# A change to a kernel

A Trainium2 kernel in Tile. Each change is traced through the code before it is run; then its result is given, and at the end why.

## The kernel

This version passes the check below.

~~~python
from contextlib import ExitStack
import concourse.bass as bass
import concourse.tile as tile
from concourse import mybir
from concourse.bass import ts
from concourse.masks import make_identity
from concourse._compat import with_exitstack
F32 = mybir.dt.float32
I32 = mybir.dt.int32
AF = mybir.ActivationFunctionType
ALU = mybir.AluOpType
AX = mybir.AxisListType
PSUM = bass.MemoryType.PSUM
P = 128
N_HEAD = 16
N_KV = 4
REP = N_HEAD // N_KV
HD = 16
PAD = 32
ROW_POS = 0
ROW_MAX = 1
ROW_HEAD = 16
EPS = 1e-5
MASKED = -3.0e38
LEAD = 10
MANUAL = {
    mybir.EngineType.PE,
    mybir.EngineType.DVE,
    mybir.EngineType.Activation,
    mybir.EngineType.Pool,
}
def alibi_slopes():
    start = 2.0 ** (-(2.0 ** (-(4 - 3))))
    return [start * start**i for i in range(N_KV)]
@with_exitstack
def attn_moe_postln_kernel(
    ctx: ExitStack,
    tc: tile.TileContext,
    x: bass.AP,
    Wq: bass.AP,
    Wk: bass.AP,
    Wv: bass.AP,
    Wo: bass.AP,
    router_w: bass.AP,
    gate_up: bass.AP,
    down: bass.AP,
    sh_gate: bass.AP,
    sh_up: bass.AP,
    sh_down: bass.AP,
    out: bass.AP,
):
    nc = tc.nc
    B, T, C = x.shape
    E, _, F2 = gate_up.shape
    FF = F2 // 2
    KC = C // P
    FC = FF // P
    QT = T // P
    NTT = B * QT
    TB = 512
    TPB = TB // P
    HALF = N_KV // 2
    NS = NTT + E - 1
    ROW = C + 4
    scale = 1.0 / HD**0.5
    x_t = x.flatten_outer_dims().rearrange("(n p) c -> p n c", p=P)
    out_t = out.flatten_outer_dims().rearrange("(n p) c -> p n c", p=P)
    const = ctx.enter_context(tc.tile_pool(name="const", bufs=1))
    stat = ctx.enter_context(tc.tile_pool(name="stat", bufs=4))
    attn_scope = ExitStack()
    acon = attn_scope.enter_context(tc.tile_pool(name="acon", bufs=1))
    xs = const.tile([P, NTT, C], F32, tag="xs", name="xs")
    wq_raw = acon.tile([P, KC, C], F32, tag="wq_raw", name="wq_raw")
    wk_raw = acon.tile([P, KC, N_KV * HD], F32, tag="wk_raw", name="wk_raw")
    wv_sb = acon.tile([P, KC, N_KV * HD], F32, tag="wv", name="wv_sb")
    wo_sb = acon.tile([P, KC, C], F32, tag="wo", name="wo_sb")
    rw_raw = acon.tile([E, C], F32, tag="rw_raw", name="rw_raw")
    nc.sync.dma_start(out=xs[:, 0:4, :], in_=x_t[:, 0:4, :])
    nc.scalar.dma_start(out=wk_raw, in_=Wk.rearrange("(c p) n -> p c n", p=P))
    nc.scalar.dma_start(out=wq_raw, in_=Wq.rearrange("(c p) n -> p c n", p=P))
    nc.scalar.dma_start(out=wv_sb, in_=Wv.rearrange("(c p) n -> p c n", p=P))
    for i in range(4, NTT, 4):
        nc.sync.dma_start(out=xs[:, i : i + 4, :], in_=x_t[:, i : i + 4, :])
    nc.sync.dma_start(out=wo_sb, in_=Wo.rearrange("(c p) n -> p c n", p=P))
    nc.sync.dma_start(out=rw_raw, in_=router_w)
    sh_gu = const.tile([P, KC, F2], F32, tag="sh_gu", name="sh_gu")
    sh_d = const.tile([P, FC, C], F32, tag="sh_d", name="sh_d")
    nc.sync.dma_start(out=sh_gu[:, :, :FF], in_=sh_gate.rearrange("(c p) f -> p c f", p=P))
    nc.sync.dma_start(out=sh_gu[:, :, FF:], in_=sh_up.rearrange("(c p) f -> p c f", p=P))
    nc.sync.dma_start(out=sh_d, in_=sh_down.rearrange("(c p) n -> p c n", p=P))
    ident = const.tile([P, P], F32, tag="ident", name="ident")
    make_identity(nc, ident)
    neg_half = const.tile([P, 1], F32, tag="neg_half", name="neg_half")
    nc.gpsimd.memset(neg_half, -0.5)
    wq_pad = acon.tile([P, KC, REP, N_KV, PAD], F32, tag="wq_pad", name="wq_pad")
    wk_pad = acon.tile([P, KC, N_KV, PAD], F32, tag="wk_pad", name="wk_pad")
    nc.vector.memset(wk_pad, 0.0)
    nc.vector.memset(wq_pad, 0.0)
    for c in range(KC):
        nc.vector.tensor_copy(
            wk_pad[:, c, :, ROW_HEAD : ROW_HEAD + HD],
            wk_raw[:, c, :].rearrange("p (g d) -> p g d", d=HD),
        )
        for g in range(N_KV):
            nc.vector.tensor_scalar_mul(
                wq_pad[:, c, :, g, ROW_HEAD : ROW_HEAD + HD],
                wq_raw[:, c, g * REP * HD : (g + 1) * REP * HD].rearrange(
                    "p (r d) -> p r d", d=HD
                ),
                scale,
            )
    rowsel = acon.tile([P, 2], F32, tag="rowsel", name="rowsel")
    qbias = acon.tile([P, 1], F32, tag="qbias", name="qbias")
    slopes = acon.tile([P, N_KV], F32, tag="slopes", name="slopes")
    nc.vector.tensor_reduce(rowsel[:, 0:1], ident[:, ROW_POS::PAD], AX.X, ALU.add)
    nc.vector.tensor_reduce(rowsel[:, 1:2], ident[:, ROW_MAX::PAD], AX.X, ALU.add)
    for g, slope in enumerate(alibi_slopes()):
        nc.vector.tensor_scalar_mul(
            slopes[:, g : g + 1], ident[:, g * PAD + ROW_POS : g * PAD + ROW_POS + 1], slope
        )
    nc.vector.tensor_reduce(qbias, slopes, AX.X, ALU.add)
    kaug = acon.tile([P, T], F32, tag="kaug", name="kaug")
    nc.gpsimd.iota(
        kaug, [[1, T]], base=0, channel_multiplier=0, allow_small_or_imprecise_dtypes=True
    )
    nc.vector.tensor_scalar(kaug, kaug, rowsel[:, 0:1], rowsel[:, 1:2], ALU.mult, ALU.add)
    mnegs = []
    for i in range(2):
        m = acon.tile([P, REP, N_KV, PAD], F32, tag=f"mneg{i}", name=f"mneg{i}")
        nc.gpsimd.memset(m, 0.0)
        mnegs.append(m)
    vs = []
    for b in range(B):
        v = acon.tile([P, QT, N_KV, PAD], F32, tag=f"v{b}", name=f"v_{b}")
        nc.gpsimd.memset(v, 0.0)
        nc.gpsimd.memset(v[:, :, :, HD : HD + 1], 1.0)
        vs.append(v)
    iota_e = const.tile([P, E], F32, tag="iota_e", name="iota_e")
    nc.gpsimd.iota(
        iota_e, [[1, E]], base=0, channel_multiplier=0, allow_small_or_imprecise_dtypes=True
    )
    x1T = const.tile([P, KC, NTT * P], F32, tag="x1T", name="x1T")
    rwT = acon.tile([P, KC, E], F32, tag="rwT", name="rwT")
    logits = const.tile([P, NTT, E], F32, tag="logits", name="logits")
    slot_x = tc.dram_tile([NS * P, ROW], F32, name="slot_x")
    slot_z = tc.dram_tile([NS * P, C], F32, name="slot_z")
    empty = acon.tile([P, ROW], F32, tag="empty", name="empty")
    nc.gpsimd.memset(empty, 0.0)
    nc.gpsimd.memset(empty[:, C : C + 1].bitcast(I32), NTT * P)
    nc.sync.dma_start(
        out=slot_x.rearrange("(n p) c -> p n c", p=P),
        in_=empty.unsqueeze(1).broadcast_to([P, NS, ROW]),
    )
    nc.sync.dma_start(
        out=slot_z.rearrange("(n p) c -> p n c", p=P),
        in_=empty[:, :C].unsqueeze(1).broadcast_to([P, NS, C]),
    )
    def layernorm(t):
        st = stat.tile([P, nc.vector.BN_STATS_DIM], F32, tag="bn", name="bn")
        mv = stat.tile([P, nc.vector.BN_AGGR_DIM], F32, tag="mv", name="mv")
        rstd = stat.tile([P, 1], F32, tag="rstd", name="rstd")
        nc.vector.bn_stats(st, t)
        nc.vector.bn_aggr(mv, st)
        nc.vector.tensor_scalar_add(rstd, mv[:, 1:2], EPS)
        nc.gpsimd.tensor_tensor(rstd, rstd, neg_half, ALU.pow)
        return lambda: nc.vector.tensor_scalar(
            t, t, mv[:, 0:1], rstd, ALU.subtract, ALU.mult
        )
    with (
        tc.tile_pool(name="xT", bufs=1) as xTp,
        tc.tile_pool(name="qk", bufs=2) as qkp,
        tc.tile_pool(name="probT", bufs=4) as ptp,
        tc.tile_pool(name="rowmax", bufs=2) as mp,
        tc.tile_pool(name="y", bufs=2) as yp,
        tc.tile_pool(name="ps_st", bufs=3, space=PSUM) as ps_st,
        tc.tile_pool(name="ps_y", bufs=1, space=PSUM) as ps_y,
        tc.tile_pool(name="ps_m", bufs=1, space=PSUM) as ps_m,
        tc.manual_schedule(engines=MANUAL),
    ):
        qT, kT, xT = {}, {}, {}
        def pj_tile(name):
            return ps_m.tile([P, 512], F32, tag="m", name=name)
        def turn_x(b, c, i):
            if b not in xT:
                xT[b] = xTp.tile([P, KC, T], F32, tag="xT", name=f"xT_{b}")
                kT[b] = qkp.tile([P, T], F32, tag="kT", name=f"kT_{b}")
                qT[b] = qkp.tile([P, REP, T], F32, tag="qT", name=f"qT_{b}")
            tp = pj_tile("xtp")
            for j in range(4):
                nc.tensor.transpose(tp[:, ts(j, P)], xs[:, b * QT + i + j, ts(c, P)], ident)
            nc.scalar.copy(xT[b][:, c, i * P : (i + 4) * P], tp)
        def project(dst, b, w, cols):
            for c in range(KC):
                nc.tensor.matmul(
                    dst, lhsT=w(c), rhs=xT[b][:, c, cols], start=(c == 0), stop=(c == KC - 1)
                )
        def wq_of(r):
            return lambda c: wq_pad[:, c, r].rearrange("p g d -> p (g d)")
        def wk_of(c):
            return wk_pad[:, c].rearrange("p g d -> p (g d)")
        def do_k(b, i, n):
            cols = slice(i * P, (i + n) * P)
            pj = pj_tile("kpj")[:, : n * P]
            project(pj, b, wk_of, cols)
            nc.vector.tensor_add(kT[b][:, cols], pj, kaug[:, cols])
        def do_q(b, r, i, n):
            cols = slice(i * P, (i + n) * P)
            pj = pj_tile("qpj")[:, : n * P]
            project(pj, b, wq_of(r), cols)
            nc.scalar.activation(qT[b][:, r, cols], pj, AF.Identity, bias=qbias)
        def do_v(b, i, n):
            pv = pj_tile("pv")[:, : n * N_KV * HD].rearrange("p (j g d) -> p j g d", j=n, d=HD)
            for j in range(n):
                for c in range(KC):
                    nc.tensor.matmul(
                        pv[:, j].rearrange("p g d -> p (g d)"),
                        lhsT=xT[b][:, c, ts(i + j, P)],
                        rhs=wv_sb[:, c, :],
                        start=(c == 0),
                        stop=(c == KC - 1),
                    )
            nc.vector.tensor_copy(vs[b][:, i : i + n, :, 0:HD], pv)
        def projections(b, i):
            for c in range(KC):
                yield 2, lambda c=c: turn_x(b, c, i)
            for j in (0, 2):
                yield 4, lambda j=j: do_k(b, i + j, 2)
            for j in (0, 2):
                for r in range(REP):
                    yield 4, lambda r=r, j=j: do_q(b, r, i + j, 2)
            for j in (0, 2):
                yield 4, lambda j=j: do_v(b, i + j, 2)
        def first_projections():
            b, cols = 0, slice(0, 512)
            xT[b] = xTp.tile([P, KC, T], F32, tag="xT", name=f"xT_{b}")
            kT[b] = qkp.tile([P, T], F32, tag="kT", name=f"kT_{b}")
            qT[b] = qkp.tile([P, REP, T], F32, tag="qT", name=f"qT_{b}")
            tp = ps_st.tile([P, KC, 512], F32, tag="st", name="xtp0")
            for c in range(KC):
                for j in range(4):
                    nc.tensor.transpose(tp[:, c, ts(j, P)], xs[:, j, ts(c, P)], ident)
            nc.scalar.copy(xT[b][:, 0, cols], tp[:, 0])
            nc.vector.tensor_copy(xT[b][:, 1, cols], tp[:, 1])
            do_k(b, 0, 4)
            for r in range(0, REP, 2):
                pj = ps_st.tile([P, 2, 512], F32, tag="st", name="qpj0")
                for j in range(2):
                    project(pj[:, j], b, wq_of(r + j), cols)
                    nc.scalar.activation(qT[b][:, r + j, cols], pj[:, j], AF.Identity, bias=qbias)
            do_v(b, 0, 4)
        def s_units(b, qt):
            units = [(0, REP, qt, 1)]
            done = 0
            while done < qt:
                n = 4 if qt - done >= 4 else 2 if qt - done >= 2 else 1
                units += [(r, 4 // n, done, n) for r in range(0, REP, 4 // n)]
                done += n
            return [(b, qt, *u) for u in units]
        rowmax, parts = {}, {}
        def start_s(unit, h):
            b, qt, r0, nr, key, n = unit
            if (b, qt) not in rowmax:
                rowmax[b, qt] = (
                    mp.tile([P, N_KV, REP, P], F32, tag="diag", name="diag"),
                    mp.tile([P, N_KV, REP, 4], F32, tag="past", name="past", bufs=6),
                )
                parts[b, qt] = {qt: 0}
            parts[b, qt].setdefault(key, len(parts[b, qt]))
            sp = ps_st.tile([P, HALF, 512], F32, tag="st", name="s_ps")
            mms = []
            for r in range(nr):
                for j in range(HALF):
                    rows = slice((h * HALF + j) * PAD, (h * HALF + j + 1) * PAD)
                    mms.append(
                        lambda r=r, j=j, rows=rows: nc.tensor.matmul(
                            sp[:, j, r * n * P : (r + 1) * n * P],
                            lhsT=qT[b][rows, r0 + r, ts(qt, P)],
                            rhs=kT[b][rows, key * P : (key + n) * P],
                            start=True,
                            stop=True,
                        )
                    )
            return sp, mms
        def end_s(unit, h, sp, last):
            b, qt, r0, nr, key, n = unit
            diag, past = rowmax[b, qt]
            gs = slice(h * HALF, (h + 1) * HALF)
            if key != qt:
                nc.vector.tensor_reduce(
                    past[:, gs, r0 : r0 + nr, parts[b, qt][key]],
                    sp.rearrange("p j (r k) -> p j r k", r=nr),
                    AX.X,
                    ALU.max,
                    negate=True,
                )
                return
            nc.scalar.copy(diag[:, gs].rearrange("p g r k -> p g (r k)"), sp)
            if last:
                nc.gpsimd.affine_select(
                    out=diag,
                    in_=diag,
                    pattern=[[0, REP * N_KV], [-1, P]],
                    compare_op=ALU.is_ge,
                    fill=MASKED,
                    base=0,
                    channel_multiplier=1,
                )
                for k in range(2):
                    ks = slice(k * HALF, (k + 1) * HALF)
                    at(
                        slot + 2 + k,
                        lambda ks=ks: nc.vector.tensor_reduce(
                            past[:, ks, :, 0], diag[:, ks], AX.X, ALU.max, negate=True
                        ),
                    )
        qS = {}
        def join_maxima(b, qt):
            past = rowmax.pop((b, qt))[1]
            nc.vector.tensor_reduce(
                mnegs[qt % 2][:, :, :, ROW_MAX].rearrange("p r g -> p g r"),
                past[:, :, :, : len(parts[b, qt])],
                AX.X,
                ALU.min,
            )
        def spread_maxima(b, qt):
            mT = ps_m.tile([P, REP, P], F32, tag="m", name="mT")
            for r in range(REP):
                nc.tensor.transpose(
                    mT[:, r, :], mnegs[qt % 2][:, r].rearrange("p g d -> p (g d)"), ident
                )
            q = mp.tile([P, REP, P], F32, tag="qS", name="qS")
            nc.vector.tensor_add(q, qT[b][:, :, ts(qt, P)], mT)
            qS[b, qt] = q
        probs, yTs = {}, {}
        def start_t(b, qt, kt, h):
            tp = ps_st.tile([P, HALF, 512], F32, tag="st", name="t_ps")
            mms = []
            for j in range(HALF):
                rows = slice((h * HALF + j) * PAD, (h * HALF + j + 1) * PAD)
                mms.append(
                    lambda j=j, rows=rows: nc.tensor.matmul(
                        tp[:, j, :],
                        lhsT=kT[b][rows, ts(kt, P)],
                        rhs=qS[b, qt][rows].rearrange("p r q -> p (r q)"),
                        start=True,
                        stop=True,
                    )
                )
            return tp, mms
        def end_t(b, qt, kt, h, tp):
            if (b, qt, kt) not in probs:
                if kt == qt:
                    p = ptp.tile([P, N_KV, 512], F32, tag="pD", name="pD", bufs=2)
                else:
                    p = ptp.tile([P, N_KV, 512], F32, tag="pT", name="pT")
                probs[b, qt, kt] = p
            p = probs[b, qt, kt][:, h * HALF : (h + 1) * HALF, :]
            if kt != qt:
                nc.scalar.activation(p, tp, AF.Exp)
                return
            nc.scalar.copy(p, tp)
            nc.gpsimd.affine_select(
                out=p,
                in_=p,
                pattern=[[0, HALF * REP], [1, P]],
                compare_op=ALU.is_ge,
                fill=MASKED,
                base=0,
                channel_multiplier=-1,
            )
            at(slot + 1, lambda: nc.scalar.activation(p, p, AF.Exp))
        def product(b, qt, kt, start, stop):
            p = probs.pop((b, qt, kt))
            if start:
                yTs[b, qt] = ps_y.tile([P, 512], F32, tag="y", name="yT")
            for g in range(N_KV):
                nc.tensor.matmul(
                    yTs[b, qt][g * PAD : (g + 1) * PAD],
                    lhsT=vs[b][:, kt, g, :],
                    rhs=p[:, g, :],
                    start=start,
                    stop=stop,
                )
            if stop:
                posts.append([slot + 1, finish(b, qt)])
                posts[-1].append(next(posts[-1][1]))
        def finish(b, qt):
            tt = b * QT + qt
            y_raw = yp.tile([P, REP, P], F32, tag="y_raw", name="y_raw")
            y_n = yp.tile([P, N_KV, REP, HD], F32, tag="y_n", name="y_n")
            y_nT = yp.tile([P, KC, P], F32, tag="y_nT", name="y_nT")
            nc.scalar.copy(y_raw.rearrange("p r q -> p (r q)"), yTs.pop((b, qt)))
            yield 2, 1
            yq = ps_m.tile([P, REP, N_KV, PAD], F32, tag="m", name="yq")
            for r in range(REP):
                nc.tensor.transpose(yq[:, r].rearrange("p g d -> p (g d)"), y_raw[:, r, :], ident)
            rs = stat.tile([P, REP, N_KV], F32, tag="rs", name="rs")
            nc.vector.reciprocal(rs, yq[:, :, :, HD])
            nc.vector.tensor_mul(
                y_n.rearrange("p g r d -> p r g d"),
                yq[:, :, :, 0:HD],
                rs.unsqueeze(3).broadcast_to([P, REP, N_KV, HD]),
            )
            yield 1, 1
            tp = ps_m.tile([P, KC, P], F32, tag="m", name="ytp")
            for c in range(KC):
                nc.tensor.transpose(
                    tp[:, c, :], y_n.rearrange("p g r d -> p (g r d)")[:, ts(c, P)], ident
                )
            nc.scalar.copy(y_nT, tp)
            yield 4, 1
            o_ps = ps_m.tile([P, C], F32, tag="m", name="o_ps")
            for c in range(KC):
                nc.tensor.matmul(
                    o_ps, lhsT=y_nT[:, c, :], rhs=wo_sb[:, c, :], start=(c == 0), stop=(c == KC - 1)
                )
            nc.vector.tensor_add(xs[:, tt, :], xs[:, tt, :], o_ps)
            at(slot + 2, layernorm(xs[:, tt, :]))
            yield 1, 4
            tp = ps_m.tile([P, KC, P], F32, tag="m", name="x1tp")
            for c in range(KC):
                nc.tensor.transpose(tp[:, c, :], xs[:, tt, ts(c, P)], ident)
            nc.scalar.copy(x1T[:, :, ts(tt, P)], tp)
            yield 2, 1
            lg = ps_m.tile([P, E], F32, tag="m", name="lg")
            for c in range(KC):
                nc.tensor.matmul(
                    lg,
                    lhsT=x1T[:, c, ts(tt, P)],
                    rhs=rwT[:, c, :],
                    start=(c == 0),
                    stop=(c == KC - 1),
                )
            nc.vector.tensor_copy(logits[:, tt, :], lg)
        order = [(0, qt) for qt in range(QT)] + [(1, qt) for qt in reversed(range(QT))]
        steps, first = [], {}
        for b, qt in order:
            first[b, qt] = len(steps)
            steps += [(b, qt, kt) for kt in [qt, *range(qt)]]
        s_queue = [u for b, qt in order for u in s_units(b, qt)]
        slot = 0
        deferred, posts, products = [], [], []
        def at(when, what):
            deferred.append((when, what))
        def run(*bursts):
            bursts = [list(m) for m in bursts]
            while any(bursts):
                for m in bursts:
                    for mm in m[:HALF]:
                        mm()
                    del m[:HALF]
        def after_burst():
            for d in [d for d in deferred if d[0] <= slot]:
                deferred.remove(d)
                d[1]()
        def pieces(room):
            if fill and len(fill) * due > total * (due - slot):
                room -= fill[0][0] + 2
                fill.pop(0)[1]()
            while room > 0:
                for p in posts:
                    if p[0] <= slot and p[2][0] <= room:
                        room -= p[2][0] + 2
                        p[2] = next(p[1], None)
                        if p[2] is None:
                            posts.remove(p)
                        else:
                            p[0] = slot + p[2][1]
                        break
                else:
                    if not fill or fill[0][0] > room:
                        return
                    room -= fill[0][0] + 2
                    fill.pop(0)[1]()
        def gap(room):
            nonlocal slot
            after_burst()
            if products and products[0][0] <= slot:
                product(*products.pop(0)[1])
                room -= 4
            for k in order:
                if slot == 2 * first[k] - 3:
                    join_maxima(*k)
                if slot == 2 * first[k] - 2:
                    spread_maxima(*k)
                    room -= 4
            pieces(room)
            slot += 1
        first_projections()
        rps = ps_m.tile([P, KC, E], F32, tag="m", name="rps")
        for c in range(KC):
            nc.tensor.transpose(rps[:, c, :], rw_raw[:, ts(c, P)], ident[:E, :E])
        nc.vector.tensor_copy(rwT, rps)
        fill = list(projections(0, 4))
        total, due = len(fill), 0
        slot = -LEAD
        for _ in range(LEAD):
            unit = s_queue.pop(0)
            sps = [start_s(unit, h) for h in range(2)]
            run(*[m for _, m in sps])
            for h in range(2):
                end_s(unit, h, sps[h][0], h == 1)
            gap(7)
        for _, piece in fill:
            piece()
        fill = [p for i in (0, 4) for p in projections(1, i)]
        total, due = len(fill), 2 * (first[order[QT]] - LEAD) - 2
        for n, (b, qt, kt) in enumerate(steps):
            unit = s_queue.pop(0) if s_queue else None
            for h in range(2):
                t = start_t(b, qt, kt, h)
                s = start_s(unit, 1 - h) if unit else (None, [])
                run(t[1], s[1])
                end_t(b, qt, kt, h, t[0])
                if unit:
                    end_s(unit, 1 - h, s[0], h == 1)
                if h == 1:
                    if kt != qt:
                        products.append((2 * n + 2, (b, qt, kt, kt == 0, False)))
                    if n + 1 == len(steps) or steps[n + 1][:2] != (b, qt):
                        ready = max(2 * n + 2, 2 * first[b, qt] + 4)
                        products.append((ready, (b, qt, qt, qt == 0, True)))
                gap(6)
        while products or posts:
            gap(6)
        after_burst()
    attn_scope.close()
    with (
        tc.tile_pool(name="wgu", bufs=1) as wgup,
        tc.tile_pool(name="route", bufs=1) as rp,
        tc.tile_pool(name="h", bufs=2) as hp,
        tc.tile_pool(name="act", bufs=2) as actp,
        tc.tile_pool(name="slot", bufs=4) as slp,
        tc.tile_pool(name="ps_gu", bufs=2, space=PSUM) as ps_gu,
        tc.tile_pool(name="ps_d", bufs=2, space=PSUM) as ps_d,
        tc.tile_pool(name="ps_t", bufs=1, space=PSUM) as ps_t,
        tc.manual_schedule(engines={mybir.EngineType.PE}),
    ):
        wgu = wgup.tile([P, E, KC, F2], F32, tag="wgu", name="wgu")
        wd = wgup.tile([P, E, FC, C], F32, tag="wd", name="wd")
        for e in range(E):
            nc.sync.dma_start(out=wgu[:, e], in_=gate_up[e].rearrange("(c p) f -> p c f", p=P))
        for e in range(E):
            nc.sync.dma_start(out=wd[:, e], in_=down[e].rearrange("(c p) n -> p c n", p=P))
        ones = rp.tile([P, P], F32, tag="ones", name="ones")
        nc.gpsimd.memset(ones, 1.0)
        before = rp.tile([P, P], F32, tag="before", name="before")
        nc.gpsimd.affine_select(
            out=before,
            in_=ones,
            pattern=[[1, P]],
            compare_op=ALU.is_gt,
            fill=0.0,
            base=0,
            channel_multiplier=-1,
        )
        same_e = rp.tile([P, E], F32, tag="same_e", name="same_e")
        nc.vector.tensor_reduce(
            same_e, ident.rearrange("p (t e) -> p e t", e=E), AX.X, ALU.add
        )
        earlier = rp.tile([P, NTT, E], F32, tag="earlier", name="earlier")
        nc.gpsimd.affine_select(
            out=earlier,
            in_=same_e.unsqueeze(1).broadcast_to([P, NTT, E]),
            pattern=[[E, NTT], [1, E]],
            compare_op=ALU.is_gt,
            fill=0.0,
            base=0,
            channel_multiplier=-1,
        )
        upto = rp.tile([P, E, E], F32, tag="upto", name="upto")
        nc.gpsimd.memset(upto, 1.0)
        nc.gpsimd.affine_select(
            out=upto,
            in_=upto,
            pattern=[[1, E], [-1, E]],
            compare_op=ALU.is_ge,
            fill=0.0,
            base=0,
            channel_multiplier=0,
        )
        starts = rp.tile([P, NTT], F32, tag="starts", name="starts")
        nc.gpsimd.iota(
            starts, [[P, NTT]], base=0, channel_multiplier=0, allow_small_or_imprecise_dtypes=True
        )
        number = rp.tile([P, NS], F32, tag="number", name="number")
        nc.gpsimd.iota(
            number, [[1, NS]], base=0, channel_multiplier=0, allow_small_or_imprecise_dtypes=True
        )
        full = [P, NTT, E]
        top = rp.tile([P, NTT], F32, tag="top", name="top")
        nc.vector.tensor_reduce(top, logits, AX.X, ALU.max)
        hot = rp.tile(full, F32, tag="hot", name="hot")
        nc.vector.tensor_tensor(hot, logits, top.unsqueeze(2).broadcast_to(full), ALU.is_equal)
        nc.vector.tensor_scalar_mul(hot, hot, -float(E))
        nc.vector.tensor_add(hot, hot, iota_e.unsqueeze(1).broadcast_to(full))
        first_e = rp.tile([P, NTT], F32, tag="first_e", name="first_e")
        nc.vector.tensor_reduce(first_e, hot, AX.X, ALU.min)
        nc.vector.tensor_tensor(hot, hot, first_e.unsqueeze(2).broadcast_to(full), ALU.is_equal)
        sig = rp.tile([P, NTT], F32, tag="sig", name="sig")
        nc.scalar.activation(sig, top, AF.Sigmoid)
        xe = rp.tile([P, NTT, ROW], F32, tag="xe", name="xe")
        nc.gpsimd.iota(
            xe[:, :, C : C + 1].bitcast(I32), [[P, NTT], [0, 1]], base=0, channel_multiplier=1
        )
        nc.gpsimd.memset(xe[:, :, C + 1 :], 0.0)
        nc.vector.tensor_mul(
            xe[:, :, :C], xs, sig.unsqueeze(2).broadcast_to([P, NTT, C])
        )
        slots = rp.tile([P, NTT], I32, tag="slots", name="slots")
        tile_e = rp.tile([P, NS], I32, tag="tile_e", name="tile_e")
        total = rp.tile([P, P], F32, tag="total", name="total")
        hot2 = hot.rearrange("p t e -> p (t e)")
        def count():
            tot = ps_t.tile([P, FC, P], F32, tag="t", name="tot")
            nc.tensor.matmul(tot[:, 0, 0:1], lhsT=hot2, rhs=ones[:, 0:1], start=True, stop=True)
            nc.vector.tensor_scalar_mul(total, ones, tot[:, 0, 0:1])
        def place():
            rank = ps_t.tile([P, FC, P], F32, tag="t", name="rank")
            nc.tensor.matmul(rank[:, 0, :], lhsT=before, rhs=hot2, start=True, stop=False)
            nc.tensor.matmul(
                rank[:, 0, :],
                lhsT=total,
                rhs=earlier.rearrange("p t e -> p (t e)"),
                start=False,
                stop=True,
            )
            nc.tensor.matmul(rank[:, 1, 0:E], lhsT=total, rhs=same_e, start=True, stop=True)
            many = rp.tile([P, E, NTT], F32, tag="many", name="many")
            tiles = rp.tile([P, E], F32, tag="tiles", name="tiles")
            ends = rp.tile([P, E], F32, tag="ends", name="ends")
            base = rp.tile([P, E], F32, tag="base", name="base")
            pairs = rp.tile([P, E, E], F32, tag="pairs", name="pairs")
            n_e = rp.tile([P, E], F32, tag="n_e", name="n_e")
            nc.vector.tensor_copy(n_e, rank[:, 1, 0:E])
            shape = [P, E, NTT]
            nc.vector.tensor_tensor(
                many,
                n_e.unsqueeze(2).broadcast_to(shape),
                starts.unsqueeze(1).broadcast_to(shape),
                ALU.is_gt,
            )
            nc.vector.tensor_reduce(tiles, many, AX.X, ALU.add)
            nc.vector.tensor_mul(pairs, upto, tiles.unsqueeze(1).broadcast_to([P, E, E]))
            nc.vector.tensor_reduce(ends, pairs, AX.X, ALU.add)
            nc.vector.tensor_sub(base, ends, tiles)
            nc.vector.tensor_scalar_mul(base, base, float(P))
            place_f = rp.tile(full, F32, tag="place_f", name="place_f")
            slot_f = rp.tile([P, NTT], F32, tag="slot_f", name="slot_f")
            nc.vector.tensor_add(
                place_f,
                rank[:, 0, :].rearrange("p (t e) -> p t e", e=E),
                base.unsqueeze(1).broadcast_to(full),
            )
            nc.vector.tensor_mul(place_f, place_f, hot)
            nc.vector.tensor_reduce(slot_f, place_f, AX.X, ALU.add)
            nc.vector.tensor_copy(slots, slot_f)
            past_e = rp.tile([P, NS, E], F32, tag="past_e", name="past_e")
            tile_f = rp.tile([P, NS], F32, tag="tile_f", name="tile_f")
            shape = [P, NS, E]
            nc.vector.tensor_tensor(
                past_e,
                ends.unsqueeze(1).broadcast_to(shape),
                number.unsqueeze(2).broadcast_to(shape),
                ALU.is_le,
            )
            nc.vector.tensor_reduce(tile_f, past_e, AX.X, ALU.add)
            nc.vector.tensor_scalar_min(tile_f, tile_f, float(E - 1))
            nc.vector.tensor_copy(tile_e, tile_f)
        def scatter(to, rows, index, last, group):
            inst = nc.gpsimd.indirect_dma_start(
                out=to,
                out_offset=bass.IndirectOffsetOnAxis(ap=index, axis=0),
                in_=rows,
                in_offset=None,
                bounds_check=last,
                oob_is_err=False,
            )
            tc.declare_no_dep(inst.ins, group=group, reason="rows differ")
            tc.add_to_no_dep_group(group, inst.ins)
        def shared(tb):
            xin = x1T[:, :, ts(tb, TB)]
            h = hp.tile([P, FC, TB], F32, tag="h", name="h")
            for f in range(FC):
                gp = ps_gu.tile([P, TB], F32, tag="g", name="gp")
                up = ps_gu.tile([P, TB], F32, tag="u", name="up")
                for dst, off in ((gp, 0), (up, FF)):
                    for c in range(KC):
                        nc.tensor.matmul(
                            dst,
                            lhsT=sh_gu[:, c, off + f * P : off + (f + 1) * P],
                            rhs=xin[:, c, :],
                            start=(c == 0),
                            stop=(c == KC - 1),
                        )
                sg = actp.tile([P, TB], F32, tag="sg", name="sg")
                nc.scalar.activation(sg, gp, AF.Silu)
                nc.vector.tensor_mul(h[:, f, :], sg, up)
            return h
        def shared_down(tb, h):
            for i in range(TPB):
                dp = ps_d.tile([P, C], F32, tag="d", name="dp")
                for f in range(FC):
                    nc.tensor.matmul(
                        dp,
                        lhsT=h[:, f, ts(i, P)],
                        rhs=sh_d[:, f, :],
                        start=(f == 0),
                        stop=(f == FC - 1),
                    )
                tt = tb * TPB + i
                nc.vector.tensor_add(xs[:, tt, :], xs[:, tt, :], dp)
                scatter(slot_z, xs[:, tt, :], slots[:, tt : tt + 1], NS * P - 1, "z")
        def fetch(i):
            row = slp.tile([P, ROW], F32, tag="row", name="row")
            nc.sync.dma_start(out=row, in_=slot_x[ts(i, P), :])
            return row
        def fetch_z(i):
            z = slp.tile([P, C], F32, tag="z", name="z")
            nc.sync.dma_start(out=z, in_=slot_z[ts(i, P), :])
            return z
        def turn(row):
            tp = ps_t.tile([P, FC, P], F32, tag="t", name="xtp")
            for c in range(KC):
                nc.tensor.transpose(tp[:, c, :], row[:, ts(c, P)], ident)
            xT = slp.tile([P, KC, P], F32, tag="xT", name="slot_xT")
            nc.scalar.copy(xT, tp[:, :KC, :])
            return xT
        def gate_and_up(xT, e):
            gp = ps_gu.tile([P, FF], F32, tag="g", name="gp")
            up = ps_gu.tile([P, FF], F32, tag="u", name="up")
            for dst, off in ((gp, 0), (up, FF)):
                for c in range(KC):
                    nc.tensor.matmul(
                        dst,
                        lhsT=xT[:, c, :],
                        rhs=wgu[:, bass.ds(e, 1), c, off : off + FF],
                        start=(c == 0),
                        stop=(c == KC - 1),
                    )
            sg = actp.tile([P, FF], F32, tag="sg", name="sg")
            nc.scalar.activation(sg, gp, AF.Silu)
            h = slp.tile([P, FF], F32, tag="slot_h", name="slot_h", bufs=2)
            nc.vector.tensor_mul(h, sg, up)
            return h
        def turn_h(h):
            tp = ps_t.tile([P, FC, P], F32, tag="t", name="htp")
            for f in range(FC):
                nc.tensor.transpose(tp[:, f, :], h[:, ts(f, P)], ident)
            hT = slp.tile([P, FC, P], F32, tag="hT", name="slot_hT", bufs=2)
            nc.scalar.copy(hT, tp)
            return hT
        def down_and_norm(row, z, hT, e):
            dp = ps_d.tile([P, C], F32, tag="d", name="dp")
            for f in range(FC):
                nc.tensor.matmul(
                    dp,
                    lhsT=hT[:, f, :],
                    rhs=wd[:, bass.ds(e, 1), f, :],
                    start=(f == 0),
                    stop=(f == FC - 1),
                )
            nc.vector.tensor_add(z, z, dp)
            layernorm(z)()
            scatter(
                out.flatten_outer_dims(),
                z,
                row[:, C : C + 1].bitcast(I32),
                NTT * P - 1,
                "out",
            )
        def expert_of(i):
            return nc.values_load(
                tile_e[0:1, i : i + 1],
                engines=(mybir.EngineType.PE,),
                min_val=0,
                max_val=E - 1,
                skip_runtime_bounds_check_because="a count of at most E, bounded by E - 1",
            )
        hs = None
        for tb in range(NTT * P // TB):
            h = shared(tb)
            if tb == 0:
                count()
            if tb > 0:
                shared_down(tb - 1, hs)
            if tb == 0:
                place()
                for tt in range(NTT):
                    scatter(slot_x, xe[:, tt, :], slots[:, tt : tt + 1], NS * P - 1, "x")
            hs = h
        rows = {i: fetch(i) for i in range(2)}
        xTs = {0: turn(rows[0])}
        shared_down(NTT * P // TB - 1, hs)
        zs = {0: fetch_z(0)}
        hTs, es = {}, {}
        for i in range(NS):
            es[i] = expert_of(i)
            h = gate_and_up(xTs.pop(i), es[i])
            if i + 2 < NS:
                rows[i + 2] = fetch(i + 2)
            if i + 1 < NS:
                zs[i + 1] = fetch_z(i + 1)
            if i + 1 < NS:
                xTs[i + 1] = turn(rows[i + 1])
            if i > 0:
                down_and_norm(rows.pop(i - 1), zs.pop(i - 1), hTs.pop(i - 1), es.pop(i - 1))
            hTs[i] = turn_h(h)
        down_and_norm(rows.pop(NS - 1), zs.pop(NS - 1), hTs.pop(NS - 1), es.pop(NS - 1))
_INS = [
    "L0_attn_x",
    "L0_attn_Wq",
    "L0_attn_Wk",
    "L0_attn_Wv",
    "L0_attn_Wo",
    "L0_ffn_router_w",
    "L0_ffn_gate_up_proj",
    "L0_ffn_down_proj",
    "L0_ffn_shared_gate_w",
    "L0_ffn_shared_up_w",
    "L0_ffn_shared_down_w",
]
_OUTS = [((2, 1024, 256), "float32")]
def kernel(**inputs):
    import numpy as _np
    import concourse.bacc as _bacc
    import concourse.tile as _tile
    from concourse import mybir as _mybir
    from concourse.bass_utils import run_bass_kernel_spmd as _run
    nc = _bacc.Bacc("TRN2", target_bir_lowering=False, num_devices=1)
    arrays, args = {}, []
    for name in _INS:
        a = _np.ascontiguousarray(inputs[name])
        arrays[f"in_{name}_dram"] = a
        args.append(
            nc.dram_tensor(
                f"in_{name}_dram", a.shape, _mybir.dt.from_np(a.dtype), kind="ExternalInput"
            ).ap()
        )
    for i, (shape, dtype) in enumerate(_OUTS):
        dt = _mybir.dt.from_np(_np.dtype(dtype))
        args.append(nc.dram_tensor(f"out_{i}_dram", shape, dt, kind="ExternalOutput").ap())
    with _tile.TileContext(nc) as tc:
        attn_moe_postln_kernel(tc, *args)
    r = _run(nc, [arrays], core_ids=[0])
    got = tuple(r.results[0][f"out_{i}_dram"] for i in range(len(_OUTS)))
    return got[0]
~~~

## The check

Each version is built for the chip and then run in the instruction-level simulator with its race detector on. The run must end, and the outputs must be finite and agree with the reference within bounds. A version can fail by a data race, a semaphore race, a deadlock, NaN or inf, wrong values, a read of memory that it has not written, or a refusal by the build. The simulator fills memory that was never written with NaN and refuses most reads of bytes that still belong to an earlier tile. Tile gives a tile its slot at its first write; tiles of one tag take their slots in the order in which the code first writes them, while other ready work may be reordered; a deadlock over slots is found when the kernel is built.

## Change 1, to the kernel above

~~~diff
--- before.py
+++ after.py
@@ -143,17 +143,13 @@
     rwT = acon.tile([P, KC, E], F32, tag="rwT", name="rwT")
     logits = const.tile([P, NTT, E], F32, tag="logits", name="logits")
     slot_x = tc.dram_tile([NS * P, ROW], F32, name="slot_x")
-    slot_z = tc.dram_tile([NS * P, C], F32, name="slot_z")
+    z_dram = tc.dram_tile([NTT * P, C], F32, name="z_dram")
     empty = acon.tile([P, ROW], F32, tag="empty", name="empty")
     nc.gpsimd.memset(empty, 0.0)
     nc.gpsimd.memset(empty[:, C : C + 1].bitcast(I32), NTT * P)
     nc.sync.dma_start(
         out=slot_x.rearrange("(n p) c -> p n c", p=P),
         in_=empty.unsqueeze(1).broadcast_to([P, NS, ROW]),
-    )
-    nc.sync.dma_start(
-        out=slot_z.rearrange("(n p) c -> p n c", p=P),
-        in_=empty[:, :C].unsqueeze(1).broadcast_to([P, NS, C]),
     )
     def layernorm(t):
         st = stat.tile([P, nc.vector.BN_STATS_DIM], F32, tag="bn", name="bn")
@@ -169,9 +165,10 @@
     with (
         tc.tile_pool(name="xT", bufs=1) as xTp,
         tc.tile_pool(name="qk", bufs=2) as qkp,
-        tc.tile_pool(name="probT", bufs=4) as ptp,
+        tc.tile_pool(name="probT", bufs=3) as ptp,
         tc.tile_pool(name="rowmax", bufs=2) as mp,
         tc.tile_pool(name="y", bufs=2) as yp,
+        tc.tile_pool(name="sh", bufs=2) as shp,
         tc.tile_pool(name="ps_st", bufs=3, space=PSUM) as ps_st,
         tc.tile_pool(name="ps_y", bufs=1, space=PSUM) as ps_y,
         tc.tile_pool(name="ps_m", bufs=1, space=PSUM) as ps_m,
@@ -432,6 +429,50 @@
                     stop=(c == KC - 1),
                 )
             nc.vector.tensor_copy(logits[:, tt, :], lg)
+        def shared_pieces(tb):
+            h = []
+            def gate_or_up(f, cols, off, sg):
+                if not h:
+                    h.append(shp.tile([P, FC, TB], F32, tag="h", name="h_sh", bufs=1))
+                ps = pj_tile("gups")[:, : TB // 2]
+                for c in range(KC):
+                    nc.tensor.matmul(
+                        ps,
+                        lhsT=sh_gu[:, c, off + f * P : off + (f + 1) * P],
+                        rhs=x1T[:, c, tb * TB + cols : tb * TB + cols + TB // 2],
+                        start=(c == 0),
+                        stop=(c == KC - 1),
+                    )
+                if not off:
+                    sg.append(shp.tile([P, TB // 2], F32, tag="sg", name="sg_sh"))
+                    nc.scalar.activation(sg[0], ps, AF.Silu)
+                else:
+                    nc.vector.tensor_mul(h[0][:, f, cols : cols + TB // 2], sg[0], ps)
+            def down_half(i, z, k):
+                if not z:
+                    z.append(shp.tile([P, C], F32, tag="z", name="z_sh"))
+                tt, cols = tb * TPB + i, slice(k * P, (k + 1) * P)
+                ps = pj_tile("dps")[:, :P]
+                for f in range(FC):
+                    nc.tensor.matmul(
+                        ps,
+                        lhsT=h[0][:, f, ts(i, P)],
+                        rhs=sh_d[:, f, cols],
+                        start=(f == 0),
+                        stop=(f == FC - 1),
+                    )
+                nc.vector.tensor_add(z[0][:, cols], xs[:, tt, cols], ps)
+                if k:
+                    nc.sync.dma_start(out=z_dram[ts(tt, P), :], in_=z[0])
+            for f in range(FC):
+                for cols in (0, TB // 2):
+                    sg = []
+                    for off in (0, FF):
+                        yield 4, lambda f=f, c=cols, o=off, s=sg: gate_or_up(f, c, o, s)
+            for i in range(TPB):
+                z = []
+                for k in range(2):
+                    yield 4, lambda i=i, z=z, k=k: down_half(i, z, k)
         order = [(0, qt) for qt in range(QT)] + [(1, qt) for qt in reversed(range(QT))]
         steps, first = [], {}
         for b, qt in order:
@@ -454,7 +495,7 @@
                 deferred.remove(d)
                 d[1]()
         def pieces(room):
-            if fill and len(fill) * due > total * (due - slot):
+            if fill and len(fill) * (due - since) > total * (due - slot):
                 room -= fill[0][0] + 2
                 fill.pop(0)[1]()
             while room > 0:
@@ -492,7 +533,7 @@
             nc.tensor.transpose(rps[:, c, :], rw_raw[:, ts(c, P)], ident[:E, :E])
         nc.vector.tensor_copy(rwT, rps)
         fill = list(projections(0, 4))
-        total, due = len(fill), 0
+        total, since, due = len(fill), -LEAD, 0
         slot = -LEAD
         for _ in range(LEAD):
             unit = s_queue.pop(0)
@@ -504,9 +545,13 @@
         for _, piece in fill:
             piece()
         fill = [p for i in (0, 4) for p in projections(1, i)]
-        total, due = len(fill), 2 * (first[order[QT]] - LEAD) - 2
+        total, since, due = len(fill), 0, 2 * (first[order[QT]] - LEAD) - 2
         for n, (b, qt, kt) in enumerate(steps):
             unit = s_queue.pop(0) if s_queue else None
+            if kt == qt and (b, qt) == order[QT]:
+                assert not fill
+                fill = [p for tb in range(T // TB) for p in shared_pieces(tb)]
+                total, since, due = len(fill), slot + 8, 2 * len(steps) + 4
             for h in range(2):
                 t = start_t(b, qt, kt, h)
                 s = start_s(unit, 1 - h) if unit else (None, [])
@@ -521,7 +566,7 @@
                         ready = max(2 * n + 2, 2 * first[b, qt] + 4)
                         products.append((ready, (b, qt, qt, qt == 0, True)))
                 gap(6)
-        while products or posts:
+        while products or posts or fill:
             gap(6)
         after_burst()
     attn_scope.close()
@@ -678,10 +723,12 @@
             )
             tc.declare_no_dep(inst.ins, group=group, reason="rows differ")
             tc.add_to_no_dep_group(group, inst.ins)
-        def shared(tb):
+        def shared(tb, also=()):
             xin = x1T[:, :, ts(tb, TB)]
             h = hp.tile([P, FC, TB], F32, tag="h", name="h")
             for f in range(FC):
+                if f < len(also):
+                    also[f]()
                 gp = ps_gu.tile([P, TB], F32, tag="g", name="gp")
                 up = ps_gu.tile([P, TB], F32, tag="u", name="up")
                 for dst, off in ((gp, 0), (up, FF)):
@@ -709,15 +756,23 @@
                         stop=(f == FC - 1),
                     )
                 tt = tb * TPB + i
-                nc.vector.tensor_add(xs[:, tt, :], xs[:, tt, :], dp)
-                scatter(slot_z, xs[:, tt, :], slots[:, tt : tt + 1], NS * P - 1, "z")
+                z = actp.tile([P, C], F32, tag="zt", name="zt")
+                nc.vector.tensor_add(z, xs[:, tt, :], dp)
+                nc.sync.dma_start(out=z_dram[ts(tt, P), :], in_=z)
         def fetch(i):
             row = slp.tile([P, ROW], F32, tag="row", name="row")
             nc.sync.dma_start(out=row, in_=slot_x[ts(i, P), :])
             return row
-        def fetch_z(i):
-            z = slp.tile([P, C], F32, tag="z", name="z")
-            nc.sync.dma_start(out=z, in_=slot_z[ts(i, P), :])
+        def fetch_z(i, row):
+            z = zs[i % len(zs)]
+            nc.gpsimd.indirect_dma_start(
+                out=z,
+                out_offset=None,
+                in_=z_dram,
+                in_offset=bass.IndirectOffsetOnAxis(ap=row[:, C : C + 1].bitcast(I32), axis=0),
+                bounds_check=NTT * P - 1,
+                oob_is_err=False,
+            )
             return z
         def turn(row):
             tp = ps_t.tile([P, FC, P], F32, tag="t", name="xtp")
@@ -777,22 +832,18 @@
                 max_val=E - 1,
                 skip_runtime_bounds_check_because="a count of at most E, bounded by E - 1",
             )
-        hs = None
-        for tb in range(NTT * P // TB):
-            h = shared(tb)
-            if tb == 0:
-                count()
-            if tb > 0:
-                shared_down(tb - 1, hs)
-            if tb == 0:
-                place()
-                for tt in range(NTT):
-                    scatter(slot_x, xe[:, tt, :], slots[:, tt : tt + 1], NS * P - 1, "x")
-            hs = h
+        zs = [rp.tile([P, C], F32, tag=f"z{i}", name=f"z{i}") for i in range(4)]
+        for z in zs:
+            nc.gpsimd.memset(z, 0.0)
+        h_last = shared(3, (lambda: None, count, place))
+        for tt in range(NTT):
+            scatter(slot_x, xe[:, tt, :], slots[:, tt : tt + 1], NS * P - 1, "x")
+        h = shared(2)
+        shared_down(3, h_last)
         rows = {i: fetch(i) for i in range(2)}
         xTs = {0: turn(rows[0])}
-        shared_down(NTT * P // TB - 1, hs)
-        zs = {0: fetch_z(0)}
+        shared_down(2, h)
+        z = {0: fetch_z(0, rows[0])}
         hTs, es = {}, {}
         for i in range(NS):
             es[i] = expert_of(i)
@@ -800,13 +851,12 @@
             if i + 2 < NS:
                 rows[i + 2] = fetch(i + 2)
             if i + 1 < NS:
-                zs[i + 1] = fetch_z(i + 1)
-            if i + 1 < NS:
+                z[i + 1] = fetch_z(i + 1, rows[i + 1])
                 xTs[i + 1] = turn(rows[i + 1])
             if i > 0:
-                down_and_norm(rows.pop(i - 1), zs.pop(i - 1), hTs.pop(i - 1), es.pop(i - 1))
+                down_and_norm(rows.pop(i - 1), z.pop(i - 1), hTs.pop(i - 1), es.pop(i - 1))
             hTs[i] = turn_h(h)
-        down_and_norm(rows.pop(NS - 1), zs.pop(NS - 1), hTs.pop(NS - 1), es.pop(NS - 1))
+        down_and_norm(rows.pop(NS - 1), z.pop(NS - 1), hTs.pop(NS - 1), es.pop(NS - 1))
 _INS = [
     "L0_attn_x",
     "L0_attn_Wq",
~~~

### Trace

1. The hunks in order.
 - `slot_z` and its zero fill go; `z_dram` [NTT*P, C] comes.
 - probT goes from 4 to 3 bufs; pool `sh` comes (h, sg, z).
 - `shared_pieces` puts batch 0's shared expert into the attention phase, through PSUM tag "m" (1 buf).
 - `pieces` gains `since`; a second `fill` starts at `order[QT]`; the drain loop also waits for `fill`.
 - The tail computes tb 3 and 2 only, writes `z_dram` by plain DMA, and gathers z by row index into four pre-zeroed tiles.

2. Sizes. C=256, T=1024, B=2, so KC=2, QT=8, NTT=16; `rank[:, 0, :].rearrange("p (t e) -> p t e", e=E)`, added into `place_f` of shape [P, NTT, E], gives E=8. FF is not printed. `gp` [P, FF] in one bank gives FC<=4, and `place` in `also[2]` needs FC>=3. In bytes per partition with FC=4: const 46144, stat 640, acon 28864, xT 8192, qk 40960, probT 40960, rowmax 22016, y 8192, sh 12288, total 208256. The usable space is about 208 KiB, so it fits; a fourth pT buffer would give 216448. The cut to 3 fits FC=4, where FC=3 would not have needed it. FC=4 is used below.

3. Do three pT tiles suffice? Step n writes its tile at slots 2n and 2n+1 and `products` readies it at 2n+2. The tile of n+3 waits for a product issued about two steps earlier. At a query tile's end two products are ready if qt > 0, and run at 2n+2 and 2n+3. This closes.

4. Is x1T written before the pieces read it? Batch 0 ends at step 35; its last products run at slots 72 and 73. Finish of (0,7) goes 74 (cost 2), 75 (cost 1), 77 (cost 4), 81 (the x1T copy). The only fill piece before 81 is at slot 79, and it is of tb 0. Tokens 4..7 are read after 24 pieces. The layernorm at 79 is also earlier. Closed by the order of tb in `fill`. `assert not fill` holds: the earlier fill was due at slot 50 and forces one piece per late gap, and 72 is past that.

5. Do h, sg and z in `sh` turn over? h has 1 buf, and tb 1's first write follows all of tb 0's down halves. sg is written and read by neighbouring pieces. z has 2 bufs and leaves by DMA. No cycle here.

6. Does fill starve the posts? A forced piece costs 4+2=6 and runs before posts, so even `gap(6)` leaves room 0. There are 2*(16+8)=48 pieces, since=80, due=148. Forcing occurs when L*68 > 48*(148-slot), or 17L > 12(148-slot). About 0.7 pieces per gap are forced, and a post stage must find one of the other gaps, with room 2 if a product ran. A finish has five such stages, while query tiles end ever closer together.

7. First trips: 79 eager, L=47; 82 and 83 forced, L=45; 84 unforced (765 against 768), where (0,7) ends; 85 and 86 forced, 87 eager, L=42; 89 and 90 forced, L=40. Finish (1,7) starts at 89 and advances at 91, 94, 97, 101, 104. Finish (1,6) starts at 103 and advances at 104, 108, 111, 118, 121. Forced at 119 and 120, L=19.

8. Later trips.
 - (1,5) starts at 115: stages 121, 125, 131, 135, 138.
 - (1,4) starts at 125: cost 2 at 128, cost 1 at 135, cost 4 still waiting.
 - (1,3) starts at 133: cost 2 at 142 (17*4=68 against 72, unforced, room 2 after the product).
 - (1,2) starts at 139: 139, 140, 141 forced, L=4; 142's room goes to (1,3).
 - (1,1) starts at 143: 143 and 144 forced, L=2.
 - 145 is unforced (34 against 36) and its room 6 goes to the cost-4 stage of (1,4), oldest in `posts`.
 - (1,0)'s product is ready at max(144, 2*71+4)=146; it runs at 146 and starts its finish. Slots 146 and 147 are forced, L=0.

9. What does this do to `y_raw`, pool y with bufs=2? Each finish runs its `nc.scalar.copy(y_raw...)` at once, in `product`. The tile is released only after the yq transposes of the cost-2 stage. At slot 146 those of (1,2) and (1,1) are still unissued, so (1,0)'s copy is a third live y_raw. It waits on the transposes of (1,2), which come later in the code.

10. Is that wait only a delay? Activation and PE are both in `MANUAL`, so each keeps the code's order. After 147, slot 148 has room 6 and no fill. (1,4) is not ready until 149; (1,3) goes first with cost 1: PE transposes into `ytp`, tag "m", then `nc.scalar.copy(y_nT, tp)` on Activation. Room 3 remains, and (1,2) follows with cost 2: its `yq` is also tag "m", with one buffer. So yq's transposes need ytp released, that is the y_nT copy; this copy stands behind (1,0)'s y_raw copy on Activation; that one needs the y_raw of (1,2), read by the very yq transposes. The cycle is closed: y_raw copy, yq transposes, y_nT copy, y_raw copy. Activation is in `MANUAL`, so nothing written later for that engine can pass the blocked copy.

11. Did the former code meet this? With no fill in batch 1, posts have nearly every gap and y_raw is turned promptly; the backlog comes from the new fill.

12. Remaining places. The gather writes SBUF from DRAM on the Pool queue, a legal indirect DMA. Empty rows carry index NTT*P, beyond `bounds_check`, and leave the zeroed or old finite z; their output scatter is dropped too. All 16 blocks of `z_dram` are written: 0..7 by pieces, 8..15 by the tail. The name `zs` is bound before `fetch_z` is called. With `also`, count falls before f=1 and place before f=2, each with its own ps_t tile. No fault there.

13. Weighing: the tail looks sound and the space fits. The only fault found is the slot cycle at slots 146 to 148, fixed by the static emission order and found when the kernel is built. The one reservation is FC, inferred as 4; with 3 there would be fewer forced gaps. The forecast is a deadlock over y_raw and the single "m" bank.

Verdict before the run: it deadlocks (chance of passing: 14 in 100).

### Result

The version deadlocked.

~~~text
DeadlockException: Deadlock detected!
Tile y_raw_3346 (needed by I-3349, InstTensorCopy from kernel.py::389) is waiting for a slot of tag 'y_raw' (without tag= or offset=, a tile's tag is its name) of pool 'y' (bufs=2); all of that tag's slots are held by y_raw_3235, y_raw_3311.
Tile yq_3369 (needed by I-3370, InstMatmult from kernel.py::393) is waiting for a slot of tag 'm' of pool 'ps_m' (bufs=1); all of that tag's slots are held by ytp_3365.
If the tiles on a line above must be live at the same time, raise bufs= for their tag or give some of them another tag.
  line 893, in kernel: with _tile.TileContext(nc) as tc:
~~~

## Trying a fix

Steps 9 and 10 of the trace found this fault: `y_raw_3346` is the copy of (1,0), `y_raw_3235` and `y_raw_3311` are the unturned tiles of (1,2) and (1,1), and `yq_3369` behind `ytp_3365` closes the cycle. The repair tried here supplies a third `y_raw` slot, leaving the fill's pace alone.

~~~diff
--- before.py
+++ after.py
@@ -384,5 +384,5 @@
         def finish(b, qt):
             tt = b * QT + qt
-            y_raw = yp.tile([P, REP, P], F32, tag="y_raw", name="y_raw")
+            y_raw = yp.tile([P, REP, P], F32, tag="y_raw", name="y_raw", bufs=3)
             y_n = yp.tile([P, N_KV, REP, HD], F32, tag="y_n", name="y_n")
             y_nT = yp.tile([P, KC, P], F32, tag="y_nT", name="y_nT")
~~~

With three slots the copy of (1,0) waits for no later transpose. After slot 147 the stages of (1,2), (1,1) and (1,0) turn at 148, 150 and 153; `y_n` and `y_nT` never need more than two tiles. The tag grows by 2048 bytes, so the attention phase takes 210304 of about 208 KiB. The tail counts to 210528. The remaining risk is a fault in the gather or the tail that the deadlock hid. Chance of passing: 85 in 100.

The patched version passed the check.

The pass confirms that a third `y_raw` slot lets the build finish and that the gather and the tail hold in the simulator; the patched version was not run on a chip. The patch cures the fault for the check and takes back nothing of the change. It gives up 2048 bytes per partition. The ids do not name query tiles, so (1,0), (1,2) and (1,1) rest on the slot count. Letting `pieces` serve `posts` before a forced piece is another place where a mend could be tried.

## Why change 1 failed

The rule comes from the code and the message: engines in `MANUAL` keep the written order, so a slot that a first write needs must be freed by work that can finish without passing that write. Before the change batch 1 had no fill once its own projections were done, so its finishes did not compete with forced pieces for a gap, and two `y_raw` slots were enough.

On a chip. The build stops while the instructions are being ordered, so no program exists and nothing reaches a chip.

The trace in hindsight. Step 10 decided it, on the counts of steps 7 to 9: the recounted forced gaps (L=47 after 79, 19 after 120, 4 after 141, 0 after 147) and the five stages of each finish agree. The message confirms both blocked tags; which query tiles its ids stand for remains likely. Step 2 rested on an inferred FC=4, which no message prints; its sum of 208256 bytes recounts, and the third `y_raw` slot brings it to 210304, under about 208 KiB. Steps 3 to 5 and 12 named no second fault, and the pass of the patched version bears them out.

To carry over. When filler work is added to a hand-ordered schedule and takes room before pending stages, count how many stages that hold a slot can pile up against that tag's bufs, and follow the blocked first write through the manual engine order and any one-buffer PSUM tag.
